# Two-layer graph attention with packed adjacency and neighbour-row gathering

A Trainium2 kernel in raw Bass, and a series of changes to it. Each change is traced through the code, then its result is given.

The first part runs layer 0 and leaves packed adjacency words, the layer-0 result and the layer-1 rows in DRAM. In layer 1 the first `SP0` row tiles go through dense groups: Scalar and Vector build scaled high and low halves `Vp` and `Vn` and masked adjacency chunks, and Tensor accumulates them into eight PSUM banks over `NC` chunks per group. The other `NS` tiles are sparse: GpSimd gathers neighbour rows into `gat` in `NB` batches of `GB` rows, Scalar computes the exponentials for their weights in `weights`, and Vector adds the weighted rows in `add_row`, woven between the dense chunks. If a flag in `redi` is set, further dense groups follow. Hand-overs between engines and DMAs are ordered by counting semaphores such as `ix_ready`, `gathered`, `row_added`, `vhi1_ready` and `chunk_used`.

## The inputs

The reference program's inputs, by name, type and shape:

~~~text
x: float32 [8192, 256]
adj: int32 [8192, 8192]
L0_gnn_W: float32 [256, 256]
L0_gnn_a: float32 [512]
L1_gnn_a: float32 [512, 1]
~~~

## The kernel

This version passes the check below. Parts that the changes do not touch are left out, as marked.

~~~python
import concourse.bass as bass
from concourse import mybir
from contextlib import ExitStack
def two_layer_graph_attention(nc, x, adj, w0, a0, a1, pack_w, key_w, key_pos, ident, out):
    f32, f16 = mybir.dt.float32, mybir.dt.float16
    bf16, u16, i32 = mybir.dt.bfloat16, mybir.dt.uint16, mybir.dt.int32
    ALU = mybir.AluOpType
    ACT = mybir.ActivationFunctionType
    AX = mybir.AxisListType
    RMAX = bass.bass_isa.ReduceOp.max
    P = 128
    N, D = x.shape
    T = N // P
    EPS = 1e-5
    SLOPE0 = 0.2
    SLOPE1 = 0.01
    VS = 2048.0
    BITS = 16
    WPB = P // BITS
    ROW = D + 2
    DV = D + 1
    Q = 4
    QC = N // Q
    QB = QC // P
    XC = 8
    XB = 4
    LAG = 6
    UN = 8
    NPK = 4
    PKL = 3
    NX = 4
    SP0 = T // 2
    NS = T - SP0
    KW = 8
    KPB = P // KW
    NK = N // KW
    SLOTS = 24
    ROUNDS = 3
    pk_d = nc.dram_tensor("packed_adj", (T, P, T * WPB), u16).ap()
    x1_d = nc.dram_tensor("x_after_layer0", (T, P, D), f32).ap()
    h_d = nc.dram_tensor("h_of_layer1", (T, P, ROW), f32).ap()
    h1_d = nc.dram_tensor("h1_row", (T, P), f32).ap()
# ... lines 43 to 46 left out
    with outer:
        def psum(name):
            return outer.enter_context(nc.psum_tensor(name, [P, 512], f32))
        bank = [psum(f"bank{i}") for i in range(8)]
        h1all = outer.enter_context(nc.sbuf_tensor("h1all", [P, T], f32))
        h2all = outer.enter_context(nc.sbuf_tensor("h2all", [P, T], f32))
        cand = outer.enter_context(nc.sbuf_tensor("cand", [P, NS + 1, SLOTS], f32))
        cnt = outer.enter_context(nc.sbuf_tensor("cnt", [P, NS], f32))
        full = outer.enter_context(nc.sbuf_tensor("full", [P, 4], f32))
        idf = outer.enter_context(nc.sbuf_tensor("idf", [P, P], f32))
        ctx = ExitStack()
        with ctx:
            def sb(name, shape, dt):
                return ctx.enter_context(nc.sbuf_tensor(name, shape, dt))
            def sem(name):
                return ctx.enter_context(nc.semaphore(name))
            H = sb("H", [P, T, ROW], f32)
# ... lines 64 to 198 left out
                def load(t, b, first):
                    for q in range(Q):
                        if not first:
                            sp.wait_ge(conv_done, t * Q - Q + q + 1)
                        sp.dma_start(adj_i[:, q, :], adj_v[bass.ds(t, 1), :, q * QC:(q + 1) * QC]
                                     .rearrange("o p n -> p (o n)")).then_inc(adj_in[q], 16)
                def load_x(t, b, first):
                    if not first:
                        sp.wait_ge(x1_ready, t - NX + 1)
                    sp.dma_start(xt[:, b, :], x_v[:, bass.ds(t, 1), :]
                                 .rearrange("p o d -> p (o d)")).then_inc(xt_in[b], 16)
                def store_words(t, pb):
                    sp.wait_ge(pk_ready, t + 1)
                    sp.dma_start(pk_d[bass.ds(t, 1), :, :].rearrange("o p n -> p (o n)"),
                                 pk[:, pb, :]).then_inc(pk_out[pb], 16)
                def store(t, b):
                    sp.wait_ge(x1_ready, t + 1)
                    sp.dma_start(x1_d[bass.ds(t, 1), :, :].rearrange("o p n -> p (o n)"),
                                 x1[:, b, :]).then_inc(x1_out[b], 16)
                    sp.wait_ge(h12_kept, 3 * t + 3)
                    sp.dma_start(h_d[bass.ds(t, 1), :, :].rearrange("o p n -> p (o n)"),
                                 hh[:, b, :]).then_inc(hh_out[b], 16)
# ... lines 221 to 243 left out
            @block.gpsimd
            def _(pool):
                nc.gpsimd.memset(hh[:, :, D:ROW], 1.0).then_inc(ones_set, 1)
                nc.gpsimd.memset(H[:, :, D:ROW], 1.0).then_inc(ones_set, 1)
                nc.gpsimd.memset(eps[:, :], EPS).then_inc(ones_set, 1)
                pool.wait_ge(rmax_ready, 1)
                nc.gpsimd.partition_all_reduce(Mb[:, :], rmax[:, :], P, RMAX).then_inc(M_ready, 1)
                with pool.Fori(0, NS) as m:
                    pool.wait_ge(ksg_ready, m * 4 + 4)
                    nc.gpsimd.tensor_tensor(ksg[:, :], ksg[:, :], keypos[:, :], ALU.mult)\
                        .then_inc(kmul_ready, 1)
                    pool.wait_ge(kmul_ready, m + 1)
                    nc.gpsimd.tensor_tensor(kraw, kraw, ksg[:, :], ALU.add).then_inc(keys_ready, 1)
            @block.scalar
            def _(act):
                act.wait_ge(ones_set, 3)
                for c in range(T // XC):
# ... lines 261 to 264 left out
                    with act.Fori(c * XC, c * XC + XC) as t:
                        nc.scalar.activation(H[:, t, 0:D], H[:, t, 0:D], ACT.Relu,
                                             scale=rstd[:, bass.ds(t, 1)],
                                             bias=nmr[:, bass.ds(t, 1)]).then_inc(h_ready, 1)
                def convert(t, b, qs, first):
                    for q in qs:
                        act.wait_ge(adj_in[q], (t + 1) * 16)
                        if not first and q == qs[0]:
                            act.wait_ge(pack_done, t - 1)
                        nc.scalar.activation(adj_f[:, b, q * QC:(q + 1) * QC], adj_i[:, q, :],
                                             ACT.Copy).then_inc(conv_done, 1)
# ... lines 276 to 279 left out
                def weigh(t, j, first):
                    if not first:
                        act.wait_ge(v0_ready, t - 3)
                    nc.scalar.activation(vtmp[:, j, :], H[:, t, :], ACT.Copy,
                                         scale=p0s[:, bass.ds(t, 1)]).then_inc(vtmp_ready, 1)
                for t in range(4):
                    weigh(t, t, True)
# ... lines 287 to 299 left out
                def copy_aggT(t):
                    act.wait_ge(tr_ready, t + 1)
                    nc.scalar.activation(aggT[:, :, :].rearrange("p c n -> p (c n)"), tps[:, 0:D],
                                         ACT.Copy).then_inc(aggT_ready, 1)
                def copy_keys(t, first=False):
                    act.wait_ge(keys_ps, t - SP0 + 1)
                    if not first:
                        act.wait_ge(keys_used, t - SP0)
                    for i in range(2):
                        half = slice(i * NK // 2, (i + 1) * NK // 2)
# ... lines 310 to 350 left out
            def _(dve):
# ... lines 352 to 372 left out
                for c in range(T // XC):
# ... lines 374 to 386 left out
                    nc.vector.scalar_tensor_tensor(nmr[:, cs], mv[:, cs, 0], -1.0, rstd[:, cs],
                                                   ALU.mult, ALU.mult).then_inc(nmr_ready, 1)
                    if c:
                        dots(c - 1)
# ... lines 391 to 412 left out
                dve.wait_ge(M_ready, 1)
                nc.vector.tensor_scalar(nM[:, :], Mb[:, :], -1.0, None, ALU.mult).then_inc(nM_ready, 1)
                dve.wait_ge(p0_ready, 1)
                nc.vector.tensor_scalar(p0s[:, :], p0[:, :], VS, None, ALU.mult).then_inc(p0s_ready, 1)
                with dve.Fori(0, T // 4) as k:
                    for j in range(4):
# ... lines 419 to 422 left out
                        nc.vector.tensor_tensor(V0[:, t, 1, :], vtmp[:, j, :], V0[:, t, 0, :],
                                                ALU.subtract).then_inc(v0_ready, 1)
                def normalise(t, b):
                    dve.wait_ge(acc_ready, t + 1)
                    nc.vector.reciprocal(rden[:, :], acc[b][:, D:DV]).then_inc(rden_ready, 1)
                    dve.wait_ge(rden_ready, t + 1)
                    nc.vector.tensor_scalar(agg[:, :], acc[b][:, 0:D], rden[:, :], None, ALU.mult)\
                        .then_inc(agg_ready, 1)
                def keep_dots(t, b):
                    nc.vector.tensor_copy(h1all[:, bass.ds(t, 1)], h12[:, 0:1]).then_inc(h12_kept, 1)
                    nc.vector.tensor_copy(h2all[:, bass.ds(t, 1)], h12[:, 1:2]).then_inc(h12_kept, 1)
                    nc.vector.tensor_copy(hh[:, b, DV:ROW], h12[:, 1:2]).then_inc(h12_kept, 1)
                def finish(t, b, n_in, reuse, kept):
                    dve.wait_ge(ysb_ready, t + 1)
                    nc.vector.scalar_tensor_tensor(lr[:, :], ysb[:, :], SLOPE0, ysb[:, :], ALU.mult,
                                                   ALU.max).then_inc(lr_ready, 1)
                    dve.wait_ge(lr_ready, t + 1)
                    dve.wait_ge(xt_in[b], n_in)
# ... lines 441 to 454 left out
                    nc.vector.scalar_tensor_tensor(nmr1[:, :], mv1[:, 0:1], -1.0, rstd1[:, :],
                                                   ALU.mult, ALU.mult).then_inc(nmr1_ready, 1)
                    dve.wait_ge(hh_ready, t + 1)
                    if kept is not None:
# ... lines 459 to 466 left out
                def extract(t, j):
# ... lines 468 to 470 left out
                    for i in range(SLOTS // 8):
                        top = k24[:, j, 8 * i:8 * i + 8]
                        nc.vector.max(top, kraw).then_inc(top_ready, 1)
                        if i < SLOTS // 8 - 1:
                            dve.wait_ge(top_ready, m * 5 + 2 * i + 1)
# ... lines 476 to 481 left out
                def decode(e):
                    n = [0]
                    PER = 6 + 5 * ROUNDS - 1 + 6
                    def done(instruction):
                        n[0] += 1
                        instruction.then_inc(dec_ready, 1)
                        dve.wait_ge(dec_ready, e * PER + n[0])
# ... lines 489 to 510 left out
                    for j in range(UN):
                        words = kc[:, j, :, :]
                        for i in range(SLOTS // 8):
                            top = c24[:, j, 8 * i:8 * i + 8]
                            nc.vector.max(top, words).then_inc(c24_ready, 1)
                            if i < SLOTS // 8 - 1:
                                dve.wait_ge(c24_ready, (e * UN + j) * 5 + 2 * i + 1)
# ... lines 518 to 541 left out
                def counts(t):
                    return (16 * ((t + 1) // NPK) or None, 16 * ((t - 1) // NX + 1),
                            16 * ((t - 1) // NX) or None, 3 * (t - 1) or None)
# ... lines 545 to 547 left out
                def body(k, lists):
                    for j in range(UN):
                        done = (j - 1) // NX
                        step(k * UN + j, j, k * 32 + 16 * ((j + 1) // NPK),
                             k * 32 + 16 * (done + 1), k * 32 + 16 * done,
                             k * 3 * UN + 3 * (j - 1), lists=lists)
                        if lists and j == 0:
                            decode(k - SP0 // UN - 1)
# ... lines 556 to 572 left out
            @block.tensor
            def _(pe):
                pe.wait_ge(const_in, 16 * 7)
                pe.wait_ge(ulhs_ready, 2)
                for c in range(2):
                    last = nc.tensor.matmul(ups[:, c * P:(c + 1) * P], ulhs[:, c, :], idf[:, :],
                                            start=True, stop=True)
                last.then_inc(ups_ready, 1)
                def pack(t, b, first):
                    if not first:
                        pe.wait_ge(pk_ready, t - 1)
                    for q in range(Q):
                        pe.wait_ge(conv_done, t * Q + q + 1)
                        for jb in range(q * QB, (q + 1) * QB):
                            last = nc.tensor.matmul(pkps[b][:, jb * WPB:(jb + 1) * WPB],
# ... lines 588 to 590 left out
                def keys(t, b):
                    pe.wait_ge(adjT_ready, t + 1)
                    if t is not SP0:
                        pe.wait_ge(ksg_ready, (t - SP0) * 4)
                    for jb in range(T):
                        at = jb * KPB % (NK // 2)
# ... lines 597 to 600 left out
                def transpose_agg(t):
                    pe.wait_ge(agg_ready, t + 1)
                    for c in range(2):
                        last = nc.tensor.transpose(tps[:, c * P:(c + 1) * P],
                                                   agg[:, c * P:(c + 1) * P], idf[:, :])
                    last.then_inc(tr_ready, 1)
                def project(t):
                    pe.wait_ge(aggT_ready, t + 1)
                    for c in range(2):
                        last = nc.tensor.matmul(yps[:, 0:D], aggT[:, c, :], w_sb[:, c, :],
                                                start=(c == 0), stop=(c == 1))
                    last.then_inc(y_ready, 1)
                def aggregate(t, b, v0_wait=False, reuse=True, tail=True):
                    pe.wait_ge(adjT_ready, t + 1)
                    if reuse:
                        pe.wait_ge(agg_ready, t - 1)
                    for jb in range(T):
                        if v0_wait:
                            pe.wait_ge(v0_ready, jb + 1)
                        for s in range(2):
                            last = nc.tensor.matmul(acc[b][:, 0:DV], adjT_h[:, b, jb, :],
# ... lines 622 to 653 left out
        G = 4
        NG = T // G
        NGD = SP0 // G
        GC = G * P
        CB = 4
        NC = T // CB
        HS = 4
        GB = 8
        NB = SLOTS // GB
        GT = NS // NGD
        BIG = 2.0 ** 100
        SURE = 12
        STEP = 3
        CT = NC // GT
        assert CT == NB + 1
        LATE = 2
        ctx = ExitStack()
        with ctx:
            def sb(name, shape, dt):
                return ctx.enter_context(nc.sbuf_tensor(name, shape, dt))
            def sem(name):
                return ctx.enter_context(nc.semaphore(name))
            Vp = sb("Vp", [P, T, 2, ROW], f16)
            Vn = sb("Vn", [P, T, 2, ROW], f16)
            adjp = sb("adjp", [P, 2, CB, GC], u16)
            adjp_h = adjp[:, :, :, :].bitcast(f16)
            adjn = sb("adjn", [P, 2, CB, GC], u16)
            adjn_h = adjn[:, :, :, :].bitcast(f16)
            adjn_b = adjn[:, :, :, :].bitcast(bf16)
            pkg = sb("pkg", [P, 2, G, T * WPB], u16)
            h1bc = sb("h1bc", [P, 2, GC], f32)
            hs = sb("hs", [P, HS, ROW], f32)
            x1g = sb("x1g", [P, G, D], f32)
            evp = sb("evp", [P, G, DV], f32)
            evn = hs[:, :, 0:DV]
            gat = sb("gat", [P, NB, GB, ROW], f32)
            sacc = sb("sacc", [P, 2, DV], f32)
            x1s = sb("x1s", [P, 2, D], f32)
            ix = sb("ix", [P, 2, SLOTS], i32)
            e8 = sb("e8", [P, 2, 2, GB], f32)
            m8 = sb("m8", [P, GB], f32)
            w8 = sb("w8", [P, GB], f32)
            hb = sb("hb", [P, 2, T + 1], f32)
            hbt = sb("hbt", [P, 2, 2], f32)
            srd = sb("srd", [P, 1], f32)
            h1T = sb("h1T", [T, P], f32)
            M1 = sb("M1", [P, 4], f32)
# ... lines 701 to 704 left out
            E = sb("E", [P, 2, T], f32)
# ... lines 706 to 724 left out
            redi_ready = sem("redi_ready")
            gat_zero = sem("gat_zero")
            nh2_ready = sem("nh2_ready")
            negM_ready = sem("negM_ready")
            E_ready = sem("E_ready")
            Es_ready = sem("Es_ready")
            sM_ready = sem("sM_ready")
            s01_ready = sem("s01_ready")
            tM_ready = sem("tM_ready")
            dM_ready = sem("dM_ready")
            ab_ready = sem("ab_ready")
            vhi1_ready = sem("vhi1_ready")
            v_ready = sem("v_ready")
            sign_ready = sem("sign_ready")
            bits_ready = sem("bits_ready")
            pos_ready = sem("pos_ready")
            neg_ready = sem("neg_ready")
            chunk_used = sem("chunk_used")
            evp_ready = sem("evp_ready")
            evn_ready = sem("evn_ready")
            den2_ready = sem("den2_ready")
            den_ready = sem("den_ready")
            rd_ready = sem("rd_ready")
            fac_ready = sem("fac_ready")
            on_ready = sem("on_ready")
# ... lines 750 to 768 left out
            def _(sp):
                def load_words(g, b):
                    sp.dma_start(pkg[:, b, :, :], pk_d[bass.ds(g * G, G), :, :]
                                 .rearrange("g p n -> p g n")).then_inc(pkg_in[b], 16)
                def load_h1(g, b):
                    sp.dma_start(h1bc[:, b, :], h1_d[bass.ds(g * G, G), :]
                                 .rearrange("g p -> (g p)").rearrange("(o n) -> o n", o=1)
                                 .partition_broadcast(P)).then_inc(h1bc_in[b], 16)
                for b in range(HS):
                    sp.dma_start(hs[:, b, :], h_d[b]).then_inc(h_in[b], 16)
                load_words(0, 0)
                load_words(1, 1)
                sp.wait_ge(h1T_sb, 1)
                sp.dma_start(h1_d, h1T[:, :]).then_inc(h1_out, 16)
                sp.wait_ge(h1_out, 16)
                load_h1(0, 0)
                load_h1(1, 1)
                with sp.Fori(1, T // HS) as k:
                    for b in range(HS):
                        sp.wait_ge(v_ready, (k - 1) * (2 * HS) + 2 * b + 2)
                        sp.dma_start(hs[:, b, :], h_d[bass.ds(k * HS + b, 1), :, :]
                                     .rearrange("o p n -> p (o n)")).then_inc(h_in[b], 16)
                def group(g, b, ahead, first):
                    if not first:
                        sp.wait_ge(o_out, g * 16)
                    sp.dma_start(x1g[:, :, :], x1_d[bass.ds(g * G, G), :, :]
                                 .rearrange("g p n -> p g n")).then_inc(x1g_in, 16)
                    if ahead:
                        sp.wait_ge(bits_ready, g * NC + NC)
                        load_words(g + 2, b)
                        sp.wait_ge(sign_ready, g * NC + NC)
                        load_h1(g + 2, b)
                    sp.wait_ge(o_ready, g * G + G)
                    sp.dma_start(out_v[:, bass.ds(g * G, G), :], x1g[:, :, :]).then_inc(o_out, 16)
                group(0, 0, True, True)
                group(1, 1, True, False)
                with sp.Fori(1, NGD // 2 - 1) as k:
                    for b in range(2):
                        group(k * 2 + b, b, True, False)
                group(NGD - 2, 0, False, False)
                group(NGD - 1, 1, False, False)
                sp.wait_ge(o_out, NGD * 16)
                for b in range(2):
                    sp.wait_ge(so_out[b], NS // 2 * 16)
                with sp.If(sp.value_load(redi[0:1, NS + 1:NS + 2]) > 0):
                    load_words(NGD, 0)
                    load_words(NGD + 1, 1)
                    load_h1(NGD, 0)
                    load_h1(NGD + 1, 1)
                    with sp.Fori(NGD // 2, NG // 2 - 1) as k:
                        for b in range(2):
                            group(k * 2 + b, b, True, False)
                    group(NG - 2, 0, False, False)
                    group(NG - 1, 1, False, False)
                    sp.wait_ge(o_out, NG * 16)
            @block.gpsimd
            def _(pool):
                nc.gpsimd.memset(gat[:, :, :, :], 0.0).then_inc(gat_zero, 1)
                nc.gpsimd.memset(pdum[:, :], 0.0).then_inc(gat_zero, 1)
                pool.wait_ge(mx_ready, 1)
                nc.gpsimd.partition_all_reduce(red[:, :], red_in[:, :], P, RMAX).then_inc(M_all, 1)
                pool.wait_ge(redi_ready, 1)
                pool.wait_ge(gat_zero, 2)
                h_rows = h_d.rearrange("t p n -> (t p) n")
                fetched = [pool.alloc_register(f"fetched{r}") for r in range(NB)]
                for r in range(NB):
                    pool.reg_mov(fetched[r], 0)
                def batch_complete(r):
                    pool.wait_ge(gat_in[r], pool.snap(fetched[r]))
                    pool.sem_inc(gathered, 1)
                def gather_tile(m, b, first):
                    count = pool.value_load(redi[0:1, bass.ds(m, 1)])
                    for i in range(NB):
                        pool.wait_ge(ix_ready, m + 1)
                        if not first:
                            pool.wait_ge(row_added, (m - 1) * SLOTS + (i + 1) * GB)
                        if not first or i:
                            pool.wait_ge(pdum_done, m * NB + i)
                        nc.gpsimd.tensor_tensor(pdum[:, 0:1], pdum[:, 1:2], pdum[:, 1:2], ALU.mult)\
                            .then_inc(pdum_done, 1)
                        def fetch(slots):
                            for s in slots:
                                pool.indirect_dma_start(
                                    gat[:, i, s - i * GB, :], None, h_rows,
                                    bass.IndirectOffsetOnAxis(ap=ix[:, b, s:s + 1], axis=0))\
                                    .then_inc(gat_in[i], 16)
                            pool.reg_add(fetched[i], fetched[i], 16 * len(slots))
                        def fetch_if(s0, s1):
                            with pool.If(count > s0):
                                fetch(range(s0, s1))
                        s = i * GB
                        end = s + GB
                        told = first and i == 0
                        while s < end:
                            if s < SURE:
                                e = min(end, SURE, s + STEP)
                                fetch(range(s, e))
                            else:
                                e = min(end, s + STEP - (s - SURE) % STEP)
                                fetch_if(s, e)
                            s = e
                            if not told:
                                batch_complete((i - 1) % NB)
                                told = True
                gather_tile(0, 0, True)
                gather_tile(1, 1, False)
                with pool.Fori(1, NS // 2) as k:
                    for b in range(2):
                        gather_tile(k * 2 + b, b, False)
                batch_complete(NB - 1)
            @block.scalar
            def _(act):
                for b in range(2):
                    act.dma_start(x1s[:, b, :], x1_d[SP0 + b]).then_inc(x1s_in[b], 16)
                act.wait_ge(negM_ready, 2)
                nc.scalar.activation(E[:, 0, :], h2all[:, :], ACT.Exp, bias=M1[:, 2:3])\
                    .then_inc(E_ready, 1)
                nc.scalar.activation(E[:, 1, :], h2all[:, :], ACT.Exp, scale=SLOPE1, bias=M1[:, 3:4])\
                    .then_inc(E_ready, 1)
                act.wait_ge(dM_ready, 2)
                nc.scalar.activation(ab[:, :, :], dM[:, :, :], ACT.Exp).then_inc(ab_ready, 1)
                act.wait_ge(Es_ready, 1)
                def high_halves(t, j, n_in):
                    act.wait_ge(h_in[j], n_in)
                    for s, V in ((0, Vp), (1, Vn)):
                        nc.scalar.activation(V[:, t, 0, :], hs[:, j, :], ACT.Copy,
                                             scale=Es[:, s, t:t + 1]).then_inc(vhi1_ready, 1)
                def signs(n, b, g2, c, reuse):
                    if reuse:
# ... lines 898 to 903 left out
                def sums(g, first):
                    act.wait_ge(chunk_used, g * NC + NC)
                    if not first:
                        act.wait_ge(op_ready, g * G)
                    for i in range(G):
                        nc.scalar.activation(evn[:, i, :], bank[2 * i + 1][:, 0:DV], ACT.Copy)\
                            .then_inc(evn_ready, 1)
                def scale_sums(g):
                    act.wait_ge(fac_ready, g * 2 + 2)
                    act.wait_ge(evn_ready, g * G + G)
                    for i in range(G):
                        nc.scalar.activation(evn[:, i, 0:D], evn[:, i, 0:D], ACT.Copy,
                                             scale=fac[:, 1, i:i + 1]).then_inc(on_ready, 1)
                def weights(q, i):
                    act.wait_ge(gathered, q + 1)
                    if q is not 0 and q is not 1:
                        act.wait_ge(m8_ready, q - 1)
                    for k, scale in ((0, 1.0), (1, SLOPE1)):
                        nc.scalar.activation(e8[:, i % 2, k, :], gat[:, i % NB, :, DV], ACT.Exp, scale=scale,
                                             bias=hbt[:, i // NB % 2, k:k + 1]).then_inc(e8_ready, 1)
                def tile_out(m, b, fill=True):
                    act.wait_ge(so_ready, m + 1)
# ... lines 926 to 931 left out
                def group(g, g2, next_in, first=False):
                    if first:
                        signs(0, 0, 0, 0, False)
                    for c in range(NC):
                        if first:
                            for j in range(CB):
                                high_halves(c * CB + j, j % HS, (c * CB + j) // HS * 16 + 16)
                        if c % CT:
                            k = c // CT * NB + c % CT - 1
                            weights(k if first else g * (GT * NB) + k, k)
                        if c < NC - 1:
                            signs(g * NC + c + 1, (c + 1) % 2, g2, c + 1, not first or c >= 1)
                        if c == 1 and not first:
                            scale_sums(g - 1)
                        if c % CT == 0 and (c or not first):
                            t = c // CT - 1
                            tile_out(g * GT + t, t % 2, not (first and t == 0))
                    if next_in is not None:
                        act.wait_ge(h1bc_in[1 - g2], next_in)
                        signs(g * NC + NC, 0, 1 - g2, 0, True)
                    sums(g, first)
# ... lines 953 to 964 left out
                    def dense(g, g2, n_in, tail):
                        act.wait_ge(h1bc_in[g2], n_in)
                        for c in range(NC):
                            signs(g * NC + c, c % 2, g2, c, True)
                            if c == 1 and tail:
                                scale_sums(g - 1)
                        sums(g, False)
# ... lines 972 to 975 left out
                            dense(k * 2 + b, b, k * 16 + 16, True)
                    scale_sums(NG - 1)
            @block.vector
            def _(dve):
                nc.vector.tensor_copy(red_in[:, 0:NS], cnt[:, :])
                nc.vector.reduce_max(red_in[:, NS:NS + 1], h2all[:, :], AX.X)
                nc.vector.reduce_max(red_in[:, NS + 1:NS + 2], full[:, :], AX.X).then_inc(mx_ready, 1)
                dve.wait_ge(h1T_ps, 1)
                nc.vector.tensor_copy(h1T[:, :], bank[7][0:T, 0:P]).then_inc(h1T_sb, 1)
                nc.vector.tensor_scalar(nh2[:, :], h2all[:, :], -BIG, None, ALU.mult)\
                    .then_inc(nh2_ready, 1)
                def indices(m, b):
                    nc.vector.tensor_copy(hbt[:, b, :], hb[:, :, bass.ds(m + SP0, 1)]
                                          .rearrange("p k o -> p (k o)"))
                    nc.vector.tensor_scalar(ix[:, b, :], cand[:, bass.ds(m, 1), :]
                                            .rearrange("p o s -> p (o s)"), -1.0, 0.0, ALU.add,
                                            ALU.max).then_inc(ix_ready, 1)
                nc.vector.memset(cand[:, NS:NS + 1, :], 0.0)
                nc.vector.memset(hb[:, :, T:T + 1], 0.0)
                dve.wait_ge(M_all, 1)
                nc.vector.tensor_copy(redi[:, 0:NS], red[:, 0:NS])
                nc.vector.tensor_scalar(redi[:, NS + 1:NS + 2], red[:, NS + 1:NS + 2], 0.0, None,
                                        ALU.is_gt).then_inc(redi_ready, 1)
                Mh = red[:, NS:NS + 1]
                nc.vector.tensor_scalar(M1[:, 2:3], Mh, -1.0, None, ALU.mult).then_inc(negM_ready, 1)
                nc.vector.tensor_scalar(M1[:, 3:4], Mh, -SLOPE1, None, ALU.mult)\
                    .then_inc(negM_ready, 1)
                dve.wait_ge(negM_ready, 2)
                nc.vector.tensor_scalar(sM[:, 0, :], h1all[:, :], Mh, None, ALU.add)\
                    .then_inc(sM_ready, 1)
                dve.wait_ge(sM_ready, 1)
                nc.vector.tensor_scalar(sM[:, 1, :], sM[:, 0, :], SLOPE1, None, ALU.mult)\
                    .then_inc(s01_ready, 1)
                dve.wait_ge(s01_ready, 1)
                nc.vector.tensor_tensor(tM[:, :], sM[:, 0, :], sM[:, 1, :], ALU.max).then_inc(tM_ready, 1)
                dve.wait_ge(tM_ready, 1)
                for s in range(2):
                    nc.vector.tensor_tensor(dM[:, s, :], sM[:, s, :], tM[:, :], ALU.subtract)\
                        .then_inc(dM_ready, 1)
                dve.wait_ge(dM_ready, 2)
                for s in range(2):
                    nc.vector.tensor_scalar(hb[:, s, 0:T], dM[:, s, :], M1[:, 2 + s:3 + s], None, ALU.add)\
                        .then_inc(hb_ready, 1)
                dve.wait_ge(hb_ready, 2)
                indices(0, 0)
                dve.wait_ge(E_ready, 2)
                nc.vector.tensor_scalar(Es[:, :, :], E[:, :, :], VS, None, ALU.mult).then_inc(Es_ready, 1)
                dve.wait_ge(Es_ready, 1)
                def low_halves(t, j):
                    for s, V in ((0, Vp), (1, Vn)):
                        dve.wait_ge(vhi1_ready, 2 * t + s + 1)
                        nc.vector.scalar_tensor_tensor(V[:, t, 1, :], hs[:, j, :],
                                                       Es[:, s, t:t + 1], V[:, t, 0, :],
                                                       ALU.mult, ALU.subtract).then_inc(v_ready, 1)
                def split_chunk(n, b, g2, c, reuse, between=()):
                    if reuse:
                        dve.wait_ge(chunk_used, n - 1)
                    words = pkg[:, g2, :, :].rearrange("p g (t w) -> p t g w", w=WPB)
                    for k in range(BITS):
                        dst = adjp[:, b, :, :].rearrange("p t (g i) -> p t g i", g=G)\
                            [:, :, :, k * WPB:(k + 1) * WPB]
                        src = words[:, c * CB:(c + 1) * CB, :, :]
                        if k <= 14:
                            i = nc.vector.tensor_scalar(dst, src, 1 << k, 14 - k, ALU.bitwise_and,
                                                        ALU.logical_shift_left)
                        else:
                            i = nc.vector.tensor_scalar(dst, src, 1 << k, k - 14, ALU.bitwise_and,
                                                        ALU.logical_shift_right)
                    i.then_inc(bits_ready, 1)
                    both = adjp[:, b, :, :].rearrange("p t i -> p (t i)")
                    part = adjn[:, b, :, :].rearrange("p t i -> p (t i)")
                    for step in between[:1]:
                        step()
                    dve.wait_ge(bits_ready, n + 1)
                    dve.wait_ge(sign_ready, n + 1)
                    nc.vector.tensor_tensor(part, both, part, ALU.bitwise_and).then_inc(neg_ready, 1)
                    for step in between[1:]:
                        step()
                    dve.wait_ge(neg_ready, n + 1)
                    nc.vector.tensor_tensor(both, both, part, ALU.bitwise_xor).then_inc(pos_ready, 1)
                def finish(g):
                    dve.wait_ge(chunk_used, g * NC + NC)
                    for i in range(G):
                        nc.vector.tensor_copy(evp[:, i, :], bank[2 * i][:, 0:DV]).then_inc(evp_ready, 1)
                    dve.wait_ge(evp_ready, g * G + G)
                    dve.wait_ge(evn_ready, g * G + G)
                    for s, ev in ((0, evp), (1, evn)):
                        nc.vector.tensor_tensor(den2[:, s, :], ab[:, s, bass.ds(g * G, G)],
                                                ev[:, :, D], ALU.mult).then_inc(den2_ready, 1)
                    dve.wait_ge(den2_ready, g * 2 + 2)
                    nc.vector.tensor_tensor(den[:, :], den2[:, 0, :], den2[:, 1, :], ALU.add)\
# ... lines 1067 to 1070 left out
                    for s in range(2):
                        nc.vector.tensor_tensor(fac[:, s, :], ab[:, s, bass.ds(g * G, G)], rd[:, :],
                                                ALU.mult).then_inc(fac_ready, 1)
                def finish_rows(g):
                    dve.wait_ge(fac_ready, g * 2 + 2)
                    for i in range(G):
                        dve.wait_ge(on_ready, g * G + i + 1)
                        nc.vector.scalar_tensor_tensor(evp[:, i, 0:D], evp[:, i, 0:D],
                                                       fac[:, 0, i:i + 1], evn[:, i, 0:D],
                                                       ALU.mult, ALU.add).then_inc(op_ready, 1)
                    dve.wait_ge(x1g_in, g * 16 + 16)
                    for i in range(G):
# ... lines 1083 to 1085 left out
                def batch_add(q, k, m):
                    i = k % NB
                    dve.wait_ge(e8_ready, 2 * q + 2)
                    nc.vector.tensor_tensor(m8[:, :], e8[:, k % 2, 0, :], e8[:, k % 2, 1, :],
                                            ALU.max).then_inc(m8_ready, 1)
                    dve.wait_ge(m8_ready, q + 1)
                    nc.vector.scalar_tensor_tensor(
# ... lines 1093 to 1098 left out
                def add_row(q, i, s):
                    row, w, acc = gat[:, i, s, 0:DV], w8[:, s:s + 1], sacc[:, s % 2, :]
                    if i or s >= 2:
                        dve.wait_ge(row_added, q * GB + s - 1)
                        nc.vector.scalar_tensor_tensor(acc, row, w, acc, ALU.mult, ALU.add)\
                            .then_inc(row_added, 1)
                    else:
                        nc.vector.tensor_scalar(acc, row, w, None, ALU.mult).then_inc(row_added, 1)
                def tile_finish(m, b, n_in):
                    dve.wait_ge(row_added, m * SLOTS + SLOTS)
                    nc.vector.tensor_tensor(sacc[:, 0, :], sacc[:, 0, :], sacc[:, 1, :], ALU.add)\
                        .then_inc(sacc_ready, 1)
                    dve.wait_ge(sacc_ready, m + 1)
                    nc.vector.reciprocal(srd[:, :], sacc[:, 0, D:DV]).then_inc(srd_ready, 1)
                    dve.wait_ge(srd_ready, m + 1)
                    dve.wait_ge(x1s_in[b], n_in)
# ... lines 1115 to 1117 left out
                def group(g, g2, n_in, first=False):
                    dve.wait_ge(pkg_in[g2], n_in)
                    for c in range(NC):
                        k = (c - 1) // CT * NB + (c - 1) % CT
                        late = []
                        if c % CT != 1 and (c or not first):
                            late = [lambda s=s: add_row(g * (GT * NB) + k - 1, (k - 1) % NB, s)
                                    for s in range(GB - LATE, GB)]
                        split_chunk(g * NC + c, c % 2, g2, c, not first or c >= 2, late)
                        if first:
                            for j in range(CB):
                                low_halves(c * CB + j, j % HS)
                        if c == 0 and not first:
                            finish(g - 1)
                        if c == CT and not first:
                            finish_rows(g - 1)
                        if c % CT:
                            m = g * GT + c // CT
                            if c % CT == 1:
                                indices(m + 1, (c // CT + 1) % 2)
                            batch_add(g * (GT * NB) + k, k, m)
                        elif c or not first:
                            m = g * GT + c // CT - 1
                            b = (c // CT - 1) % 2
                            tile_finish(m, b, (m - b) * 8 + 16)
# ... lines 1143 to 1168 left out
                    finish_rows(NG - 1)
            @block.tensor
            def _(pe):
                nc.tensor.transpose(bank[7][0:T, 0:P], h1all[:, :], idf[:, :]).then_inc(h1T_ps, 1)
                def group(g, first):
                    for c in range(NC):
                        n = g * NC + c
                        b = c % 2
                        pe.wait_ge(pos_ready, n + 1)
                        for jb in range(CB):
                            j = c * CB + jb
                            if first:
                                pe.wait_ge(v_ready, 2 * j + 2)
                            for i in range(G):
                                for part, (m, V) in enumerate(((adjp_h, Vp), (adjn_h, Vn))):
                                    if j == 0:
                                        if first and i == 0 and part == 0:
                                            pe.wait_ge(h1T_sb, 1)
                                        if not first:
                                            pe.wait_ge(evn_ready if part else evp_ready,
                                                       g * G - G + i + 1)
                                    for s in range(2):
                                        last = nc.tensor.matmul(
                                            bank[2 * i + part][:, 0:DV],
                                            m[:, b, jb, i * P:(i + 1) * P], V[:, j, s, 0:DV],
                                            start=(j == 0 and s == 0), stop=(j == T - 1 and s == 1))
                        last.then_inc(chunk_used, 1)
                group(0, True)
                with pe.Fori(1, NGD) as g:
                    group(g, False)
                pe.wait_ge(redi_ready, 1)
                with pe.If(pe.value_load(redi[0:1, NS + 1:NS + 2]) > 0):
                    with pe.Fori(NGD, NG) as g:
                        group(g, False)
_INS = ['x', 'adj', 'L0_gnn_W', 'L0_gnn_a', 'L1_gnn_a']
def kernel(**inputs):
# ... lines 1205 to 1210 left out
    def add(name, a):
        arrays[name] = a
        args.append(nc.dram_tensor(name, a.shape, _mybir.dt.from_np(a.dtype), kind="ExternalInput").ap())
# ... lines 1214 to 1224 left out
    out = nc.dram_tensor("out", inputs["x"].shape, _mybir.dt.float32, kind="ExternalOutput").ap()
# ... lines 1226 to 1229 left out
~~~

## The check

Each version is built for the chip and then run in the instruction-level simulator with its race detector on. The run must end, and the outputs must be finite and agree with the reference within bounds. A version can fail by a data race (a PSUM bank conflict among them), a semaphore race, a deadlock, NaN or inf, wrong values, a read of memory that it has not written, or a refusal by the build. The simulator fills memory that was never written with NaN and refuses most reads of bytes that still belong to an earlier tile.

## Change 1, to the kernel above

~~~diff
--- before.py
+++ after.py
@@ -985,13 +985,11 @@
                 nc.vector.tensor_scalar(nh2[:, :], h2all[:, :], -BIG, None, ALU.mult)\
                     .then_inc(nh2_ready, 1)
                 def indices(m, b):
-                    nc.vector.tensor_copy(hbt[:, b, :], hb[:, :, bass.ds(m + SP0, 1)]
-                                          .rearrange("p k o -> p (k o)"))
                     nc.vector.tensor_scalar(ix[:, b, :], cand[:, bass.ds(m, 1), :]
                                             .rearrange("p o s -> p (o s)"), -1.0, 0.0, ALU.add,
                                             ALU.max).then_inc(ix_ready, 1)
                 nc.vector.memset(cand[:, NS:NS + 1, :], 0.0)
-                nc.vector.memset(hb[:, :, T:T + 1], 0.0)
+                indices(0, 0)
                 dve.wait_ge(M_all, 1)
                 nc.vector.tensor_copy(redi[:, 0:NS], red[:, 0:NS])
                 nc.vector.tensor_scalar(redi[:, NS + 1:NS + 2], red[:, NS + 1:NS + 2], 0.0, None,
@@ -1000,7 +998,6 @@
                 nc.vector.tensor_scalar(M1[:, 2:3], Mh, -1.0, None, ALU.mult).then_inc(negM_ready, 1)
                 nc.vector.tensor_scalar(M1[:, 3:4], Mh, -SLOPE1, None, ALU.mult)\
                     .then_inc(negM_ready, 1)
-                dve.wait_ge(negM_ready, 2)
                 nc.vector.tensor_scalar(sM[:, 0, :], h1all[:, :], Mh, None, ALU.add)\
                     .then_inc(sM_ready, 1)
                 dve.wait_ge(sM_ready, 1)
~~~

The change drops the `hbt` copy from `indices` and the memset of the last column of `hb`, adds an `indices(0, 0)` call before the wait on `M_all`, and removes the Vector wait on `negM_ready`. Two things are to be checked: whether `hbt` is written before `weights` reads it as bias, and whether `ix_ready` rises exactly once per tile, as `gather_tile` counts it.

`weights` gives its Exp `bias=hbt[:, i // NB % 2, k:k + 1]`. Before the change `indices(m, b)` filled `hbt[:, b, :]` just ahead of the instruction that raises `ix_ready`. The rest of `indices` writes only `ix`, so `ix_ready` no longer vouches for the bias. Scalar comes to `weights` after `act.wait_ge(Es_ready, 1)`, which Vector raises behind the code of the second place, so that place is met first.

The new `indices(0, 0)` precedes the wait on `M_all`, and the call after `dve.wait_ge(hb_ready, 2)` stays. Tile 0 raises `ix_ready` twice. The first increment meets `pool.wait_ge(ix_ready, m + 1)` for `m` = 0, so after `redi_ready` GpSimd starts indirect DMAs that take their offsets from `ix[:, b, s:s + 1]` with `b` = 0.

Vector goes on to `hb` and writes `ix[:, 0, :]` again, behind `hb_ready` and no wait on `gat_in`. Write and DMA reads are unordered: a data race. Both calls compute equal indices, so on a chip this overlap alone would do no harm; the missing bias would.

Verdict: it fails with a data race.

Result: the version failed with a data race.

~~~text
RaceCondition: Single-core race (core 0)
WRITE(ix) without proper synchronization with prior op READ(ix) that updates gat_in0 to 16, but this WRITE only waited on gat_in0 >= 0.
Prior Instruction I-8397 :  PL DMACopy out=[dt.float32@gat_set:[[6192, 128], [1, 258]]] in=[dt.float32@h_of_layer1_set:[[258, 8192], [1, 258]], dt.int32@ix_set:[[48, 128], [1, 1]], R[Pool_last_index_8395]] queue=qPoolDynamic mode=Copy oob_is_err=True cce_op=AluOpType.bypass single_packet=False ant_dge_precooked=False  update:S[gat_in0]+=16
[cut]
~~~

## Change 2, to the kernel above

~~~diff
--- before.py
+++ after.py
@@ -685,6 +685,7 @@
             hs = sb("hs", [P, HS, ROW], f32)
             x1g = sb("x1g", [P, G, D], f32)
             evp = sb("evp", [P, G, DV], f32)
+            vn = evp
             evn = hs[:, :, 0:DV]
             gat = sb("gat", [P, NB, GB, ROW], f32)
             sacc = sb("sacc", [P, 2, DV], f32)
@@ -734,7 +735,9 @@
             dM_ready = sem("dM_ready")
             ab_ready = sem("ab_ready")
             vhi1_ready = sem("vhi1_ready")
-            v_ready = sem("v_ready")
+            vp_ready = sem("vp_ready")
+            vn_ready = sem("vn_ready")
+            vn_product = sem("vn_product")
             sign_ready = sem("sign_ready")
             bits_ready = sem("bits_ready")
             pos_ready = sem("pos_ready")
@@ -785,7 +788,8 @@
                 load_h1(1, 1)
                 with sp.Fori(1, T // HS) as k:
                     for b in range(HS):
-                        sp.wait_ge(v_ready, (k - 1) * (2 * HS) + 2 * b + 2)
+                        sp.wait_ge(vp_ready, (k - 1) * HS + b + 1)
+                        sp.wait_ge(vn_ready, (k - 1) * HS + b + 1)
                         sp.dma_start(hs[:, b, :], h_d[bass.ds(k * HS + b, 1), :, :]
                                      .rearrange("o p n -> p (o n)")).then_inc(h_in[b], 16)
                 def group(g, b, ahead, first):
@@ -836,9 +840,19 @@
                 def batch_complete(r):
                     pool.wait_ge(gat_in[r], pool.snap(fetched[r]))
                     pool.sem_inc(gathered, 1)
-                def gather_tile(m, b, first):
+                def low_halves(c):
+                    for t in range(c * CB, c * CB + CB):
+                        pool.wait_ge(vhi1_ready, 2 * t + 2)
+                        nc.gpsimd.tensor_scalar(vn[:, t % 2, :], hs[:, t % HS, 0:DV], Es[:, 1, t:t + 1],
+                                                None, ALU.mult).then_inc(vn_product, 1)
+                        pool.wait_ge(vn_product, t + 1)
+                        nc.gpsimd.tensor_tensor(Vn[:, t, 1, 0:DV], vn[:, t % 2, :], Vn[:, t, 0, 0:DV],
+                                                ALU.subtract).then_inc(vn_ready, 1)
+                def gather_tile(m, b, first, chunk=None):
                     count = pool.value_load(redi[0:1, bass.ds(m, 1)])
                     for i in range(NB):
+                        if chunk is not None:
+                            low_halves(chunk + i)
                         pool.wait_ge(ix_ready, m + 1)
                         if not first:
                             pool.wait_ge(row_added, (m - 1) * SLOTS + (i + 1) * GB)
@@ -870,9 +884,10 @@
                             if not told:
                                 batch_complete((i - 1) % NB)
                                 told = True
-                gather_tile(0, 0, True)
-                gather_tile(1, 1, False)
-                with pool.Fori(1, NS // 2) as k:
+                for m in range(GT):
+                    gather_tile(m, m % 2, m == 0, m * CT)
+                    low_halves(m * CT + NB)
+                with pool.Fori(GT // 2, NS // 2) as k:
                     for b in range(2):
                         gather_tile(k * 2 + b, b, False)
                 batch_complete(NB - 1)
@@ -1022,11 +1037,10 @@
                 nc.vector.tensor_scalar(Es[:, :, :], E[:, :, :], VS, None, ALU.mult).then_inc(Es_ready, 1)
                 dve.wait_ge(Es_ready, 1)
                 def low_halves(t, j):
-                    for s, V in ((0, Vp), (1, Vn)):
-                        dve.wait_ge(vhi1_ready, 2 * t + s + 1)
-                        nc.vector.scalar_tensor_tensor(V[:, t, 1, :], hs[:, j, :],
-                                                       Es[:, s, t:t + 1], V[:, t, 0, :],
-                                                       ALU.mult, ALU.subtract).then_inc(v_ready, 1)
+                    dve.wait_ge(vhi1_ready, 2 * t + 1)
+                    nc.vector.scalar_tensor_tensor(Vp[:, t, 1, :], hs[:, j, :], Es[:, 0, t:t + 1],
+                                                   Vp[:, t, 0, :], ALU.mult, ALU.subtract)\
+                        .then_inc(vp_ready, 1)
                 def split_chunk(n, b, g2, c, reuse, between=()):
                     if reuse:
                         dve.wait_ge(chunk_used, n - 1)
@@ -1178,7 +1192,8 @@
                         for jb in range(CB):
                             j = c * CB + jb
                             if first:
-                                pe.wait_ge(v_ready, 2 * j + 2)
+                                pe.wait_ge(vp_ready, j + 1)
+                                pe.wait_ge(vn_ready, j + 1)
                             for i in range(G):
                                 for part, (m, V) in enumerate(((adjp_h, Vp), (adjn_h, Vn))):
                                     if j == 0:
~~~

The change moves the low halves of `Vn` from Vector to GpSimd, computing each chunk before a gather batch, with `evp` as scratch under the name `vn`. Two things are to be checked: whether the GpSimd use of `evp` is over before `finish` writes it, and whether each `vhi1_ready` wait in `gather_tile` can be met without a `gathered` increment that GpSimd issues only later.

Tensor waits for `vn_ready` at `j + 1` before it uses `Vn[:, j, s, 0:DV]`, and the matmuls of the last chunk bring `chunk_used` to `NC`. `finish(0)` waits for that count before it copies into `evp`. By then all `T` subtractions, the last readers of `vn`, have completed, so the scratch is free.

`NB` is 3 and `CT` is 4. GpSimd runs `low_halves(0)`, batch 0, `low_halves(1)`, batch 1 with the first `gathered` increment, `low_halves(2)`, batch 2 with the second, and `low_halves(3)`. Tile 1 then opens with `low_halves(4)`. Its first `t` is 16, so it waits for `vhi1_ready` at 34. The third `gathered` increment, `batch_complete(2)`, comes after it.

Scalar raises `vhi1_ready` twice per `t`. After the `high_halves` of chunk 3 it stands at 32. In that same chunk Scalar calls `weights(2, 2)`, which waits for `gathered` at 3; the `high_halves` of chunk 4 come later. `gathered` stays at 2 and `vhi1_ready` at 32, and each engine waits for the other: a deadlock.

Verdict: it deadlocks.

Result: the version deadlocked.

~~~text
DeadlockException: Deadlock detected!
simulate(): machine quiescent with 15 timeline(s) still parked — deadlock:
  Core 0: ACT waits for PL, PL waits for ACT.
  The program has branches, so an instruction said to be still to come may never run.
  Core 0: ACT is stuck at I-9551 (EventSemaphore, just before kernel.py:937): gathered (Sem219) is 2 and must be >= 3. PL I-8614 (EventSemaphore, just befo
~~~

## Change 3, to the kernel above

~~~diff
--- before.py
+++ after.py
@@ -839,9 +839,10 @@
                 def gather_tile(m, b, first):
                     count = pool.value_load(redi[0:1, bass.ds(m, 1)])
                     for i in range(NB):
+                        r = (b * NB + i) % 2
                         pool.wait_ge(ix_ready, m + 1)
-                        if not first:
-                            pool.wait_ge(row_added, (m - 1) * SLOTS + (i + 1) * GB)
+                        if not first or i >= 2:
+                            pool.wait_ge(row_added, m * SLOTS + (i - 1) * GB)
                         if not first or i:
                             pool.wait_ge(pdum_done, m * NB + i)
                         nc.gpsimd.tensor_tensor(pdum[:, 0:1], pdum[:, 1:2], pdum[:, 1:2], ALU.mult)\
@@ -849,33 +850,27 @@
                         def fetch(slots):
                             for s in slots:
                                 pool.indirect_dma_start(
-                                    gat[:, i, s - i * GB, :], None, h_rows,
+                                    gat[:, r, s - i * GB, :], None, h_rows,
                                     bass.IndirectOffsetOnAxis(ap=ix[:, b, s:s + 1], axis=0))\
-                                    .then_inc(gat_in[i], 16)
-                            pool.reg_add(fetched[i], fetched[i], 16 * len(slots))
-                        def fetch_if(s0, s1):
-                            with pool.If(count > s0):
-                                fetch(range(s0, s1))
-                        s = i * GB
-                        end = s + GB
-                        told = first and i == 0
-                        while s < end:
-                            if s < SURE:
-                                e = min(end, SURE, s + STEP)
+                                    .then_inc(gat_in[r], 16)
+                            if len(slots):
+                                pool.reg_add(fetched[r], fetched[r], 16 * len(slots))
+                        s0, s1 = i * GB, (i + 1) * GB
+                        fetch(range(s0, min(s1, SURE)))
+                        s = max(s0, SURE)
+                        while s < s1:
+                            e = min(s1, s + STEP - (s - SURE) % STEP)
+                            with pool.If(count > s):
                                 fetch(range(s, e))
-                            else:
-                                e = min(end, s + STEP - (s - SURE) % STEP)
-                                fetch_if(s, e)
                             s = e
-                            if not told:
-                                batch_complete((i - 1) % NB)
-                                told = True
+                        if not first or i:
+                            batch_complete(1 - r)
                 gather_tile(0, 0, True)
                 gather_tile(1, 1, False)
                 with pool.Fori(1, NS // 2) as k:
                     for b in range(2):
                         gather_tile(k * 2 + b, b, False)
-                batch_complete(NB - 1)
+                batch_complete(1)
             @block.scalar
             def _(act):
                 for b in range(2):
~~~

The change makes the gather alternate between two slots of `gat`, chosen by `r`, with new `row_added` thresholds and `batch_complete` called after all of a batch's fetches. Two things are to be checked: whether each `row_added` wait covers the last read of the slot about to be refilled, and whether `weights` and `add_row` read each batch from the slot of `gat` that `gather_tile` filled.

Number the batches q = 3m + i. Then `r` is q % 2, and the new threshold `m * SLOTS + (i - 1) * GB` is 8(q - 1), the rows of batches 0 to q - 2. The previous batch put into slot `r` is q - 2, so the count covers it, provided the readers of batch q use slot q % 2.

The readers are untouched. `weights` takes `gat[:, i % NB, :, DV]` and the `late` calls pass `(k - 1) % NB` to `add_row`, both modulo 3. Batches 0 and 1 agree with `r`. Batch 2 is fetched into slot 0 and read from slot 2, which only the memset filled; that gives wrong rows but meets no write in flight.

Batch 3 is fetched into slot 1, while `weights(3, 3)` reads slot 0 after `gathered` reaches 4. That increment is `batch_complete(1)`, called after all fetches of batch 4 have been issued. It waits for `gat_in[1]` alone. Batch 4 goes to slot 0, with at least the four unconditional rows 8 to 11 counted on `gat_in[0]`. So Scalar reads slot 0 while those DMAs write it: a data race.

Verdict: it fails with a data race.

Result: the version failed with a data race.

~~~text
RaceCondition: Single-core race (core 0)
READ(gat) without proper synchronization with prior op WRITE(gat) that updates gat_in0 to 144, but this READ only waited on gat_in0 >= 128. The prior op is SDMA packets on SWDGE queue 0 (qPoolDynamic) engines 0,1,2,3,4,5,6,7,8,9,10,11,12,13,14,15 (#24 on engine 0).
Prior Instruction I-8550 :  PL DMACopy out=[dt.float32@gat_set:[[6192, 128], [1, 258]]] in=[dt.float32@h_of_layer1_set:[[258, 8192], [1, 258]], dt.int32@ix_set+32:[[48, 128], [1, 1]], R[Pool_last_index_8548]] queue=qPoolDynamic mode=Copy oob_is_err=True cce_op=AluOpType.bypass single_packet=False ant_dge_precooked=False  update:S[gat_in0]+=16
[cut]
~~~

## Change 4, to the kernel above

~~~diff
--- before.py
+++ after.py
@@ -685,6 +685,7 @@
             hs = sb("hs", [P, HS, ROW], f32)
             x1g = sb("x1g", [P, G, D], f32)
             evp = sb("evp", [P, G, DV], f32)
+            vn = evp
             evn = hs[:, :, 0:DV]
             gat = sb("gat", [P, NB, GB, ROW], f32)
             sacc = sb("sacc", [P, 2, DV], f32)
@@ -734,7 +735,9 @@
             dM_ready = sem("dM_ready")
             ab_ready = sem("ab_ready")
             vhi1_ready = sem("vhi1_ready")
-            v_ready = sem("v_ready")
+            vp_ready = sem("vp_ready")
+            vn_ready = sem("vn_ready")
+            vn_product = sem("vn_product")
             sign_ready = sem("sign_ready")
             bits_ready = sem("bits_ready")
             pos_ready = sem("pos_ready")
@@ -785,7 +788,8 @@
                 load_h1(1, 1)
                 with sp.Fori(1, T // HS) as k:
                     for b in range(HS):
-                        sp.wait_ge(v_ready, (k - 1) * (2 * HS) + 2 * b + 2)
+                        sp.wait_ge(vp_ready, (k - 1) * HS + b + 1)
+                        sp.wait_ge(vn_ready, (k - 1) * HS + b + 1)
                         sp.dma_start(hs[:, b, :], h_d[bass.ds(k * HS + b, 1), :, :]
                                      .rearrange("o p n -> p (o n)")).then_inc(h_in[b], 16)
                 def group(g, b, ahead, first):
@@ -836,9 +840,19 @@
                 def batch_complete(r):
                     pool.wait_ge(gat_in[r], pool.snap(fetched[r]))
                     pool.sem_inc(gathered, 1)
-                def gather_tile(m, b, first):
+                def low_halves(c):
+                    for t in range(c * CB, c * CB + CB):
+                        pool.wait_ge(vhi1_ready, 2 * t + 2)
+                        nc.gpsimd.tensor_scalar(vn[:, t % 2, :], hs[:, t % HS, 0:DV], Es[:, 1, t:t + 1],
+                                                None, ALU.mult).then_inc(vn_product, 1)
+                        pool.wait_ge(vn_product, t + 1)
+                        nc.gpsimd.tensor_tensor(Vn[:, t, 1, 0:DV], vn[:, t % 2, :], Vn[:, t, 0, 0:DV],
+                                                ALU.subtract).then_inc(vn_ready, 1)
+                def gather_tile(m, b, first, chunk=None):
                     count = pool.value_load(redi[0:1, bass.ds(m, 1)])
                     for i in range(NB):
+                        if chunk is not None:
+                            low_halves(chunk + i)
                         pool.wait_ge(ix_ready, m + 1)
                         if not first:
                             pool.wait_ge(row_added, (m - 1) * SLOTS + (i + 1) * GB)
@@ -870,9 +884,14 @@
                             if not told:
                                 batch_complete((i - 1) % NB)
                                 told = True
-                gather_tile(0, 0, True)
-                gather_tile(1, 1, False)
-                with pool.Fori(1, NS // 2) as k:
+                        if chunk is not None:
+                            if i == 0 and chunk:
+                                low_halves(chunk)
+                            low_halves(chunk + i + 1)
+                low_halves(0)
+                for m in range(GT):
+                    gather_tile(m, m % 2, m == 0, m * CT)
+                with pool.Fori(GT // 2, NS // 2) as k:
                     for b in range(2):
                         gather_tile(k * 2 + b, b, False)
                 batch_complete(NB - 1)
@@ -1022,11 +1041,10 @@
                 nc.vector.tensor_scalar(Es[:, :, :], E[:, :, :], VS, None, ALU.mult).then_inc(Es_ready, 1)
                 dve.wait_ge(Es_ready, 1)
                 def low_halves(t, j):
-                    for s, V in ((0, Vp), (1, Vn)):
-                        dve.wait_ge(vhi1_ready, 2 * t + s + 1)
-                        nc.vector.scalar_tensor_tensor(V[:, t, 1, :], hs[:, j, :],
-                                                       Es[:, s, t:t + 1], V[:, t, 0, :],
-                                                       ALU.mult, ALU.subtract).then_inc(v_ready, 1)
+                    dve.wait_ge(vhi1_ready, 2 * t + 1)
+                    nc.vector.scalar_tensor_tensor(Vp[:, t, 1, :], hs[:, j, :], Es[:, 0, t:t + 1],
+                                                   Vp[:, t, 0, :], ALU.mult, ALU.subtract)\
+                        .then_inc(vp_ready, 1)
                 def split_chunk(n, b, g2, c, reuse, between=()):
                     if reuse:
                         dve.wait_ge(chunk_used, n - 1)
@@ -1178,7 +1196,8 @@
                         for jb in range(CB):
                             j = c * CB + jb
                             if first:
-                                pe.wait_ge(v_ready, 2 * j + 2)
+                                pe.wait_ge(vp_ready, j + 1)
+                                pe.wait_ge(vn_ready, j + 1)
                             for i in range(G):
                                 for part, (m, V) in enumerate(((adjp_h, Vp), (adjn_h, Vn))):
                                     if j == 0:
~~~

The change moves the low halves of `Vn` to GpSimd, with `low_halves` called before the first tile and both before and after the fetches of each early batch. Two things are to be checked: whether `vn_product` and `vn_ready` rise once per `t`, as their waits count, and whether no `vhi1_ready` wait on GpSimd precedes a `gathered` increment that Scalar needs first.

`low_halves(c)` raises `vn_product` and `vn_ready` once for each of its four `t`. The diff calls `low_halves(0)` ahead of the tile loop, and batch 0 of tile 0 then opens with `low_halves(chunk + i)`, which is `low_halves(0)` again. So `t` = 0 to 3 are counted twice.

SP refills `hs[:, 0, :]` with tile 4 once `vp_ready` and `vn_ready` reach 1, and the first pass already supplies that `vn_ready`. The second pass reads `hs[:, t % HS, 0:DV]` for `t` = 0 behind `vhi1_ready` at 2, which stands only for the first load of the slot. Neither side waits for the other, so the refill and this read are a data race, and on a chip tile 4's rows could be scaled with tile 0's `Es`.

There is a second fault at the other place. In tile 1 `low_halves(4)` waits for `vhi1_ready` at 34 before the third `gathered` increment, while Scalar, at 32, stands in `weights(2, 2)` waiting for `gathered` at 3. That circle lies in tile 1; the race is in tile 0's first batch and is met first.

Verdict: it fails with a data race.

Result: the version failed with a data race.

~~~text
RaceCondition: Single-core race (core 0)
READ(hs) without proper synchronization with prior op WRITE(hs) that updates h_in0 to 32, but this READ only waited on h_in0 >= 16. The prior op is SDMA packets on HWDGE queue of SP (qSPDynamicHW) engines 0,1,2,3,4,5,6,7,8,9,10,11,12,13,14,15 (#536 on engine 0).
Prior Instruction I-8154 :  SP DMACopy out=[dt.float32@hs_set:[[1032, 128], [1, 258]], R64[SP_bcreg0_lo:SP_bcreg0_hi]] in=[dt.float32@h_of_layer1_set:R[SP_tmp_8152][[258, 128], [1, 258]], R64[SP_bcreg0_lo:SP_bcreg0_hi]] queue=qSPDynamicHW mode=Copy oob_is_err=True cce_op=AluOpType.bypass single_packet=False ant_dge_precooked=True  update:S[h_in0]+=16
[cut]
~~~

## Change 5, to the kernel above

~~~diff
--- before.py
+++ after.py
@@ -685,6 +685,7 @@
             hs = sb("hs", [P, HS, ROW], f32)
             x1g = sb("x1g", [P, G, D], f32)
             evp = sb("evp", [P, G, DV], f32)
+            vn = evp
             evn = hs[:, :, 0:DV]
             gat = sb("gat", [P, NB, GB, ROW], f32)
             sacc = sb("sacc", [P, 2, DV], f32)
@@ -734,7 +735,9 @@
             dM_ready = sem("dM_ready")
             ab_ready = sem("ab_ready")
             vhi1_ready = sem("vhi1_ready")
-            v_ready = sem("v_ready")
+            vp_ready = sem("vp_ready")
+            vn_ready = sem("vn_ready")
+            vn_product = sem("vn_product")
             sign_ready = sem("sign_ready")
             bits_ready = sem("bits_ready")
             pos_ready = sem("pos_ready")
@@ -785,7 +788,8 @@
                 load_h1(1, 1)
                 with sp.Fori(1, T // HS) as k:
                     for b in range(HS):
-                        sp.wait_ge(v_ready, (k - 1) * (2 * HS) + 2 * b + 2)
+                        sp.wait_ge(vp_ready, (k - 1) * HS + b + 1)
+                        sp.wait_ge(vn_ready, (k - 1) * HS + b + 1)
                         sp.dma_start(hs[:, b, :], h_d[bass.ds(k * HS + b, 1), :, :]
                                      .rearrange("o p n -> p (o n)")).then_inc(h_in[b], 16)
                 def group(g, b, ahead, first):
@@ -836,7 +840,15 @@
                 def batch_complete(r):
                     pool.wait_ge(gat_in[r], pool.snap(fetched[r]))
                     pool.sem_inc(gathered, 1)
-                def gather_tile(m, b, first):
+                def low_halves(c):
+                    for t in range(c * CB, c * CB + CB):
+                        pool.wait_ge(vhi1_ready, 2 * t + 2)
+                        nc.gpsimd.tensor_scalar(vn[:, t % 2, :], hs[:, t % HS, 0:DV], Es[:, 1, t:t + 1],
+                                                None, ALU.mult).then_inc(vn_product, 1)
+                        pool.wait_ge(vn_product, t + 1)
+                        nc.gpsimd.tensor_tensor(Vn[:, t, 1, 0:DV], vn[:, t % 2, :], Vn[:, t, 0, 0:DV],
+                                                ALU.subtract).then_inc(vn_ready, 1)
+                def gather_tile(m, b, first, chunk=None):
                     count = pool.value_load(redi[0:1, bass.ds(m, 1)])
                     for i in range(NB):
                         pool.wait_ge(ix_ready, m + 1)
@@ -870,9 +882,14 @@
                             if not told:
                                 batch_complete((i - 1) % NB)
                                 told = True
-                gather_tile(0, 0, True)
-                gather_tile(1, 1, False)
-                with pool.Fori(1, NS // 2) as k:
+                        if chunk is not None:
+                            if i == 0 and chunk:
+                                low_halves(chunk)
+                            low_halves(chunk + i + 1)
+                low_halves(0)
+                for m in range(GT):
+                    gather_tile(m, m % 2, m == 0, m * CT)
+                with pool.Fori(GT // 2, NS // 2) as k:
                     for b in range(2):
                         gather_tile(k * 2 + b, b, False)
                 batch_complete(NB - 1)
@@ -1022,11 +1039,10 @@
                 nc.vector.tensor_scalar(Es[:, :, :], E[:, :, :], VS, None, ALU.mult).then_inc(Es_ready, 1)
                 dve.wait_ge(Es_ready, 1)
                 def low_halves(t, j):
-                    for s, V in ((0, Vp), (1, Vn)):
-                        dve.wait_ge(vhi1_ready, 2 * t + s + 1)
-                        nc.vector.scalar_tensor_tensor(V[:, t, 1, :], hs[:, j, :],
-                                                       Es[:, s, t:t + 1], V[:, t, 0, :],
-                                                       ALU.mult, ALU.subtract).then_inc(v_ready, 1)
+                    dve.wait_ge(vhi1_ready, 2 * t + 1)
+                    nc.vector.scalar_tensor_tensor(Vp[:, t, 1, :], hs[:, j, :], Es[:, 0, t:t + 1],
+                                                   Vp[:, t, 0, :], ALU.mult, ALU.subtract)\
+                        .then_inc(vp_ready, 1)
                 def split_chunk(n, b, g2, c, reuse, between=()):
                     if reuse:
                         dve.wait_ge(chunk_used, n - 1)
@@ -1178,7 +1194,8 @@
                         for jb in range(CB):
                             j = c * CB + jb
                             if first:
-                                pe.wait_ge(v_ready, 2 * j + 2)
+                                pe.wait_ge(vp_ready, j + 1)
+                                pe.wait_ge(vn_ready, j + 1)
                             for i in range(G):
                                 for part, (m, V) in enumerate(((adjp_h, Vp), (adjn_h, Vn))):
                                     if j == 0:
~~~

The change moves the low halves of `Vn` to GpSimd, called once before the first tile and then after each early batch's fetches, with `evp` as two-slot scratch `vn`. Two things are to be checked: whether the waits on `gathered`, `vhi1_ready`, `vn_ready` and `row_added` form no cycle across the engines, and whether each slot of `vn` is read before GpSimd or `finish` overwrites it.

Batch i of tile m posts `gathered` = 3m + i, except the very first, and only then calls `low_halves(4m + i + 1)`, with `low_halves(4m)` ahead of it when i = 0 and m > 0. With the opening `low_halves(0)`, `GT` = 4 tiles cover 16 chunks once each. To reach `high_halves` of chunk 4m + i + 1 with i > 0, Scalar must pass `weights(3m + i - 1)`, which needs `gathered` at 3m + i; chunks 4m and 4m + 1 need 3m. Both counts are already posted. Batch q waits for `row_added` at 8(q - 2), rows through batch q - 3, which need `gathered` at q - 2; q - 1 is posted. SP's reload for tile t + 4 needs `vn_ready` at t + 1, from the chunk before. For m > 0 `ix_ready` at m + 1 comes from Vector's chunk 4m - 3, and `split_chunk` for chunk n waits for the matmuls through chunk n - 2, whose halves GpSimd has already made. Each of these waits points backwards.

The product for t + 2 rewrites the `vn` slot that the subtraction for t reads. Before that product GpSimd has waited for `vn_product` at t + 2, which the product for t + 1 raises, issued behind the subtraction for t, so the read comes first. `finish(0)` waits for `chunk_used` at 16, behind Tensor's wait for `vn_ready` at 64, the final subtraction.

Verdict: it passes the check.

Result: the version passed the check.
